# A change to a kernel

A Trainium2 kernel in Tile for eight cores. Each change is traced through the code before it is run; then its result is given, and at the end why.

## The inputs

From the reference program:

~~~python
kernel_name = 'mk_adaln_d1_jaxref_r8_d82fc0'
~~~

The reference program's inputs, by name, type and shape, before any split over the cores:

~~~text
L0_attn_x: bfloat16 [8, 1024, 128]
L0_attn_W1: bfloat16 [128, 128]
L0_attn_b1: bfloat16 [128]
L0_attn_W2: bfloat16 [128, 16]
L0_attn_b2: bfloat16 [16]
L0_attn_W3: bfloat16 [128, 16]
L0_attn_b3: bfloat16 [16]
L0_attn_Wl1: bfloat16 [128, 128]
L0_attn_bl1: bfloat16 [128]
L0_attn_Wl2: bfloat16 [128, 128]
L0_attn_bl2: bfloat16 [128]
L0_attn_Wf1: bfloat16 [256, 128]
L0_attn_bf1: bfloat16 [128]
L0_attn_Wf2: bfloat16 [128, 128]
L0_attn_bf2: bfloat16 [128]
L0_attn_state_init: bfloat16 [1, 128, 16]
L0_attn_A: bfloat16 [128, 16]
L0_ffn_W1: bfloat16 [8, 128, 512]
L0_ffn_b1: bfloat16 [8, 512]
L0_ffn_W2: bfloat16 [8, 512, 128]
L0_ffn_b2: bfloat16 [8, 128]
L0_ffn_Wr: bfloat16 [128, 8]
L0_ffn_br: bfloat16 [8]
L0_c: bfloat16 [8, 128]
L0_wmod: bfloat16 [128, 768]
~~~

## The kernel

This version passes the check below. Parts that the changes do not touch are left out, as marked.

~~~python
from concourse import bass, mybir
BF = mybir.dt.bfloat16
F16 = mybir.dt.float16
F32 = mybir.dt.float32
I32 = mybir.dt.int32
ACT = mybir.ActivationFunctionType
ALU = mybir.AluOpType
AX = mybir.AxisListType
ET = mybir.EngineType
NJ = 4
T = NJ * 128
TH = T // 2
POOL_PAIRS = ((0, 1, 2, 3, 4, 5, 6), (0, 1, 2, 3, 4, 5, 6, 7))
# ... lines 14 to 21 stand in the diff
def run(gen):
    while True:
        try:
            next(gen)
        except StopIteration as e:
            return e.value
def weave(main, fill, ratio, skip=0):
    res = [None, None]
    alive = [True, True]
    def step(k, g):
        if alive[k]:
            try:
                next(g)
            except StopIteration as e:
                res[k], alive[k] = e.value, False
    n, acc = 0, 0.0
    while alive[0]:
        step(0, main)
        n += 1
        if n > skip:
            acc += ratio
            while acc >= 1:
                step(1, fill)
                acc -= 1
    while alive[1]:
        step(1, fill)
    return res
def kernel(tc, ins, outs):
    nc = tc.nc
    out = outs[0]
    V, S, G, PE = nc.vector, nc.scalar, nc.gpsimd, nc.tensor
    P = lambda k: ins["L0_attn_" + k]
    F = lambda k: ins["L0_ffn_" + k]
    from contextlib import ExitStack
    with ExitStack() as st:
        cp = st.enter_context(tc.sbuf_pool(name="const", bufs=1))
        wp = st.enter_context(tc.sbuf_pool(name="work", bufs=2))
        pp = st.enter_context(tc.psum_pool(name="ps", bufs=1))
        st.enter_context(tc.manual_schedule(engines={ET.PE, ET.Activation, ET.DVE, ET.Pool, ET.SP}))
        def mm_tile(dt=F32, name="mm"):
            return pp.tile([128, 512], dt, name=name, tag="mm", bufs=3)
        def load(name, ap, shape, eng, dt=BF):
            t = cp.tile(shape, dt, name="w_" + name)
            eng.dma_start(out=t[:], in_=ap)
            return t
        colh = cp.tile([128, 6], BF, name="colh")
        nc.scalar.dma_start(out=colh[:, 0:1], in_=ins["L0_c"][:, :].rearrange("o k -> k o"))
        S.preload_act_table_set("natural_log_exp_and_others")
        xt_ = cp.tile([128, 8, 128], BF, name="x_in")
# ... lines 71 to 78 left out
        nc.sync.dma_start(out=xt_[:, 4:8, :], in_=xv[:, 4:8, :])
        io_f = cp.tile([128, 128], F32, name="io_f")
        G.iota(io_f[:], [[1, 128]], base=0, channel_multiplier=-1, allow_small_or_imprecise_dtypes=True)
        for i, k in ((1, "bl1"), (2, "bl2"), (3, "bf1"), (5, "b1")):
            nc.gpsimd.dma_start(out=colh[:, i:i + 1], in_=P(k)[:].unsqueeze(1))
        A = load("A", P("A")[:, :], [128, 16], nc.gpsimd)
        nc.gpsimd.dma_start(out=colh[:, 4:5], in_=P("bf2")[:].unsqueeze(1))
        Ar = load("Ar", P("A")[:, :].rearrange("(c e) n -> c (e n)", e=8), [16, 128], nc.gpsimd)
        h0r = load("h0", P("state_init")[0, :, :].rearrange("(c e) n -> c (e n)", e=8), [16, 128], nc.gpsimd)
        W3a = load("W3a", P("W3")[:, :], [128, 16], nc.gpsimd)
        W2a = load("W2a", P("W2")[:, :], [128, 16], nc.gpsimd)
        rows = cp.tile([2, 128], BF, name="rows")
        for i, k in enumerate(("b2", "b3")):
            nc.sync.dma_start(
                out=rows[i:i + 1, :].rearrange("o (a n) -> o a n", a=8),
                in_=P(k)[:].unsqueeze(0).unsqueeze(0).to_broadcast([1, 8, 16]))
        Wr = load("Wr", F("Wr")[:, :], [128, 8], nc.sync)
        br = load("br", F("br")[:].unsqueeze(0).to_broadcast([128, 8]), [128, 8], nc.sync)
        b1p = cp.tile([128, 512], BF, name="b1p")
        b2p = cp.tile([128, 128], BF, name="b2p")
        warm = cp.tile([128, 512], F16, name="warm")
        V.memset(warm[:], 0.0)
        eps = cp.tile([128, 1], F32, name="eps")
        V.memset(eps[:], 1e-5)
        identb = cp.tile([128, 128], BF, name="identb")
        V.tensor_scalar(identb[:], io_f[:], 0.0, None, op0=ALU.is_equal)
        ident = cp.tile([128, 128], F16, name="ident")
        V.tensor_scalar(ident[:], io_f[:], 0.0, None, op0=ALU.is_equal)
        eighth = cp.tile([128, 128], F16, name="eighth")
        V.memset(eighth[:], 0.125)
        wps = pp.tile([128, 512], F32, name="wps", tag="po", bufs=1)
        def heat(n):
            for _ in range(n):
                PE.matmul(wps[:], lhsT=warm[:, 0:128], rhs=warm[:], start=True, stop=True)
        io_j = cp.tile([128, 8], F32, name="io_j")
        G.iota(io_j[:], [[-16, 8]], base=0, channel_multiplier=1, allow_small_or_imprecise_dtypes=True)
        rev8 = cp.tile([128, 8], F32, name="rev8")
# ... lines 116 to 121 stand in the diff
            for j in range(NJ):
                V.bn_stats(bs[:, j, :], src[:, j, :])
            for j in range(NJ):
                V.bn_aggr(mv[:, j, :], bs[:, j, :])
            return mv
        def ln_rstd(mv, tag):
            lv = wp.tile([128, NJ], F32, name="lv" + tag, tag="lv")
            S.activation(lv[:], mv[:, :, 1], ACT.Ln, bias=eps[:])
            r = wp.tile([128, NJ], F32, name="r" + tag, tag="ln_r")
            S.activation(r[:], lv[:], ACT.Exp, scale=-0.5)
            return r
        def ln_rstd_v(mv, tag):
            v = wp.tile([128, NJ], F32, name="v" + tag, tag="ln_v")
            V.tensor_scalar(v[:], mv[:, :, 1], 1e-5, None, op0=ALU.add)
            yi = wp.tile([128, NJ], I32, name="yi" + tag, tag="ln_yi")
            V.tensor_scalar(yi[:], v[:].bitcast(I32), 1, None, op0=ALU.logical_shift_right)
            V.tensor_scalar(yi[:], yi[:], -1.0, float(0x5F3759DF), op0=ALU.mult, op1=ALU.add)
            y = yi[:].bitcast(F32)
            t = wp.tile([128, NJ], F32, name="t" + tag, tag="ln_t")
            r = wp.tile([128, NJ], F32, name="r" + tag, tag="ln_r")
            for it in range(2):
                V.tensor_tensor(t[:], y, y, op=ALU.mult)
                V.tensor_tensor(t[:], t[:], v[:], op=ALU.mult)
                V.tensor_scalar(t[:], t[:], -0.5, 1.5, op0=ALU.mult, op1=ALU.add)
                V.tensor_tensor(r[:], y, t[:], op=ALU.mult)
                y = r[:]
            return r
        def ln_apply(src, dst, mv, r, j):
            V.tensor_scalar(dst[:, j, :], src[:, j, :], mv[:, j, 0:1], r[:, j:j + 1],
                            op0=ALU.subtract, op1=ALU.mult)
        HV = [slice(0, TH), slice(TH, T)]
        class Ps:
            def __init__(self, split, dt=F32):
                self.t = [mm_tile(dt)]
                if split:
                    self.t.append(pp.tile([128, T], dt, name="z2", tag="z", bufs=4))
                self.parts = HV if split else [slice(0, T)]
            def items(self):
                return [(k, t[:, 0:h.stop - h.start], h) for k, (t, h) in enumerate(zip(self.t, self.parts))]
        def evac(dst, ps, bias, relu):
            for k, t, h in ps.items():
                if k == 1:
                    S.activation(dst[:, h], t, ACT.Relu if relu else ACT.Identity, bias=bias)
                elif relu:
                    V.tensor_scalar(dst[:, h], t, bias, 0.0, op0=ALU.add, op1=ALU.max)
                else:
                    V.tensor_scalar(dst[:, h], t, bias, None, op0=ALU.add)
        def mm(ps, lhsT, rhs, start=True, stop=True):
            for k, t, h in ps.items():
                PE.matmul(t, lhsT=lhsT, rhs=rhs[:, h], start=start, stop=stop)
        heat(9)
        xi0 = xt_[:, 0:NJ, :]
        col = cp.tile([128, 8], F32, name="col")
        V.tensor_copy(col[:, 0:1], colh[:, 0:1])
        cc, bl1, bl2, bf1, bf2, b1r = [col[:, i:i + 1] for i in range(6)]
        ce = cp.tile([128, 1], F32, name="ce")
        V.tensor_scalar(ce[:], cc, -1.0, 80.0, op0=ALU.mult, op1=ALU.min)
        S.activation(ce[:], ce[:], ACT.Exp)
        mvA = ln_stats(xi0, "a0")
        rA = ln_rstd(mvA, "a0")
        S.preload_act_table_set("exp_and_others")
        V.tensor_scalar(ce[:], ce[:], 1.0, None, op0=ALU.add)
        V.reciprocal(ce[:], ce[:])
        silu = cp.tile([128, 128], F16, name="silu")
        V.tensor_tensor(silu[:], ce[:].to_broadcast([128, 128]), cc.to_broadcast([128, 128]), op=ALU.mult)
        mps = mm_tile(F32, "mps")
        for k, m in enumerate((0, 1, 3, 4)):
            PE.matmul(mps[:, k:k + 1], lhsT=wmod[:, m * 128:(m + 1) * 128], rhs=silu[:, 0:1], start=True, stop=True,
                      skip_group_check=True)
        gps = mm_tile(F32, "gps")
        PE.matmul(gps[:, 0:128], lhsT=silu[:], rhs=wmod[:, 256:384], start=True, stop=True, skip_group_check=True)
        PE.matmul(gps[:, 128:256], lhsT=silu[:], rhs=wmod[:, 640:768], start=True, stop=True, skip_group_check=True)
        xnA = wp.tile([128, NJ, 128], F16, name="xnA", tag="xn")
        for j in range(NJ):
            ln_apply(xi0, xnA, mvA, rA, j)
        tpA = Ps(True, F16)
        for j in range(NJ):
            PE.transpose(tpA.t[j // 2][:, (j % 2) * 128:(j % 2) * 128 + 128], xnA[:, j, :], ident[:])
        modc = cp.tile([128, 2, 2], F32, name="modc")
        V.tensor_copy(modc[:, :, 0], mps[:, 0:4:2])
        V.tensor_scalar(modc[:, :, 1], mps[:, 1:4:2], 1.0, None, op0=ALU.add)
        sa, ca1, sb, cb1 = modc[:, 0, 0:1], modc[:, 0, 1:2], modc[:, 1, 0:1], modc[:, 1, 1:2]
        wT = mm_tile(BF, "wT")
        PE.transpose(wT[:, 0:128], Wf2[:], identb[:])
        Wf2T = cp.tile([128, 128], BF, name="Wf2T")
        W21 = cp.tile([128, 128], F16, name="W21")
        gs0 = cp.tile([128, 256], F32, name="gs0")
        b1c = cp.tile([128, 1], F32, name="b1c")
        gg = cp.tile([128, 256], F32, name="gg")
        ga_bc, gb_bc = gg[:, 0:128], gg[:, 128:256]
        diag_ga = cp.tile([128, 128], F16, name="diag_ga")
        H = cp.tile([128, 2, 16, 8], F16, name="H")
        sgn = cp.tile([128, 2, 16], F32, name="sgn")
        Zn = cp.tile([128, 128, 16], BF, name="Zn")
        Znf = Zn[:].rearrange("k j n -> k (j n)")
        W2rep = cp.tile([128, 128], BF, name="W2rep")
        W3rep = cp.tile([128, 128], BF, name="W3rep")
        na = cp.tile([128, 16], BF, name="na")
        def consts_z():
            a1 = cp.tile([128, 16], BF, name="a1")
            G.tensor_scalar(a1[:], A[:], 0.0, 2.0, op0=ALU.is_lt, op1=ALU.mult)
            G.tensor_scalar(a1[:], a1[:], -1.0, None, op0=ALU.add)
            G.tensor_tensor(na[:], a1[:], A[:], op=ALU.mult)
            for q in range(4):
                sl = slice(q * 32, q * 32 + 32)
                G.tensor_tensor(Zn[:, sl, :], identb[:, sl].unsqueeze(2).to_broadcast([128, 32, 16]),
                                na[:].unsqueeze(1).to_broadcast([128, 32, 16]), op=ALU.mult)
        def consts_w():
            G.tensor_copy(W3rep[:].rearrange("k (a n) -> k a n", a=8), W3a[:].unsqueeze(1).to_broadcast([128, 8, 16]))
            G.tensor_copy(W2rep[:].rearrange("k (a n) -> k a n", a=8), W2a[:].unsqueeze(1).to_broadcast([128, 8, 16]))
        rowc = cp.tile([128, 34], F32, name="rowc")
        b2c, b3c = rowc[:, 32:33], rowc[:, 33:34]
        def consts_p():
            cps = mm_tile(BF, "cps")
            PE.transpose(cps[:, 0:16], Ar[:], identb[0:16, 0:16])
            PE.transpose(cps[:, 16:32], h0r[:], identb[0:16, 0:16])
            PE.transpose(cps[:, 32:34], rows[:], identb[0:2, 0:2])
            S.activation(rowc[:], cps[:, 0:34], ACT.Copy)
        def consts_v():
            gsg = cp.tile([128, 256], F32, name="gsg")
            V.tensor_scalar(gsg[:], gs0[:], 0.0, 2.0, op0=ALU.is_ge, op1=ALU.mult)
            gab = cp.tile([128, 256], F32, name="gab")
            V.scalar_tensor_tensor(gab[:], gsg[:], -1.0, gs0[:], op0=ALU.add, op1=ALU.mult)
            V.tensor_scalar(gab[:], gab[:], 0.25, None, op0=ALU.max)
            V.scalar_tensor_tensor(gg[:], gsg[:], -1.0, gab[:], op0=ALU.add, op1=ALU.mult)
        def consts_g():
            G.tensor_scalar(sgn[:, 0, :], rowc[:, 0:16], 0.0, None, op0=ALU.is_ge)
            G.tensor_scalar(sgn[:, 1, :], rowc[:, 0:16], 0.0, None, op0=ALU.is_lt)
            mj0 = cp.tile([128, 8], F32, name="mj0")
            G.tensor_scalar(mj0[:], io_j[:], 0.0, None, op0=ALU.is_ge)
            maskj = cp.tile([128, 8], F32, name="maskj")
            G.tensor_scalar(maskj[:], io_j[:], 15.0, None, op0=ALU.is_le)
            G.tensor_tensor(maskj[:], maskj[:], mj0[:], op=ALU.mult)
            G.tensor_tensor(diag_ga[:], ident[:], ga_bc, op=ALU.mult)
            Hm = cp.tile([128, 16, 8], F32, name="Hm")
            G.tensor_tensor(Hm[:], rowc[:, 16:32].unsqueeze(2).to_broadcast([128, 16, 8]),
                            maskj[:].unsqueeze(1).to_broadcast([128, 16, 8]), op=ALU.mult)
            G.tensor_tensor(Hm[:], Hm[:], ga_bc.rearrange("p (c j) -> p c j", c=16), op=ALU.mult)
            G.tensor_tensor(H[:], Hm[:].unsqueeze(1).to_broadcast([128, 2, 16, 8]),
                            sgn[:].unsqueeze(3).to_broadcast([128, 2, 16, 8]), op=ALU.mult)
        def modulate(dst, tp, scale, bias):
            for k, t, h in tp.items():
                if k == 1:
                    S.activation(dst[:, h], t, ACT.Identity, bias=bias, scale=scale)
                else:
                    V.tensor_scalar(dst[:, h], t, scale, bias, op0=ALU.mult, op1=ALU.add)
        def front(i, box, tp, split, table, hooks=(), side=None):
            hT = wp.tile([128, T], F16, name="hT")
            modulate(hT, tp, ca1, sa)
            if split:
                V.tensor_copy(col[:, 1:6], colh[:, 1:6])
                S.activation(Wf2T[:], wT[:, 0:128], ACT.Copy)
                S.activation(gs0[:], gps[:, 0:256], ACT.Copy)
            yield
            ps = Ps(split)
            mm(ps, Wl1[:], hT)
            psf = Ps(split)
            mm(psf, Wf1[:, 0, :], hT, True, False)
            l1 = wp.tile([128, T], F16, name="l1")
            evac(l1, ps, bl1, True)
            yield
            ps = Ps(split)
            mm(ps, Wl2[:], l1)
            l2 = wp.tile([128, T], F16, name="l2")
            if table:
                for k, t, h in ps.items():
                    S.activation(l2[:, h], t, ACT.Tanh, bias=bl2)
                S.preload_act_table_set("natural_log_exp_and_others")
            else:
                yt = wp.tile([128, T], F32, name="yt")
                V.tensor_scalar(yt[:], ps.t[0][:], bl2, 40.0, op0=ALU.add, op1=ALU.min)
                yield
                next(side)
                yield
                S.activation(yt[:], yt[:], ACT.Exp, scale=2.0)
                S.activation(yt[:], yt[:], ACT.Ln, bias=1.0)
                yield
                S.activation(yt[:], yt[:], ACT.Exp, scale=-1.0)
                V.tensor_scalar(l2[:], yt[:], -2.0, 1.0, op0=ALU.mult, op1=ALU.add)
            for hook in hooks:
                hook()
            if split:
                w21 = mm_tile(F32, "w21")
                PE.matmul(w21[:, 0:128], lhsT=Wf2T[:], rhs=W1a[:], start=True, stop=True)
                b21 = mm_tile(F32, "b21")
                PE.matmul(b21[:, 0:1], lhsT=W1a[:], rhs=colh[:, 4:5], start=True, stop=True)
                V.tensor_copy(W21[:], w21[:, 0:128])
                V.tensor_tensor(b1c[:], b21[:, 0:1], b1r, op=ALU.add)
            yield
            mm(psf, Wf1[:, 1, :], l2, False, True)
            f1 = wp.tile([128, T], F16, name="f1")
            evac(f1, psf, bf1, True)
            yield
            ps = Ps(split)
            mm(ps, W21[:], f1)
            yc = wp.tile([128, T], F32, name="yc")
            ex = wp.tile([128, T], F32, name="ex")
            de = wp.tile([128, T], F16, name="de")
            for k, t, h in ps.items():
                V.tensor_scalar(yc[:, h], t, b1c[:], 30.0, op0=ALU.add, op1=ALU.min)
            if not split:
                yield
                next(side)
                yield
            for k, t, h in ps.items():
                S.activation(ex[:, h], yc[:, h], ACT.Exp)
            for k, t, h in ps.items():
                S.activation(yc[:, h], ex[:, h], ACT.Ln, bias=1.0)
            psx = mm_tile(F32, "psx")
            PE.matmul(psx[:], lhsT=Wf2[:], rhs=f1[:], start=True, stop=True)
            if not split:
                yield
            for k, t, h in ps.items():
                V.scalar_tensor_tensor(de[:, h], t, b1c[:], yc[:, h], op0=ALU.add, op1=ALU.max)
            xt = wp.tile([128, T], F16, name="xt")
            if split:
                S.activation(xt[:], psx[:], ACT.Identity, bias=bf2)
            else:
                V.tensor_scalar(xt[:], psx[:], bf2, None, op0=ALU.add)
            box["f"][i] = (de, xt)
            yield
        def front_c(i, box):
            de, xt = box["f"][i]
            psc = mm_tile(F32, "psc")
            PE.matmul(psc[:], lhsT=W3rep[:], rhs=xt[:], start=True, stop=True)
            Cr = box["C"][i] = wp.tile([128, T], F16, name="Cr")
            V.tensor_scalar(Cr[:], psc[:], b3c, None, op0=ALU.add)
        def front_q(i, box):
            de, xt = box["f"][i]
            psb = mm_tile(F32, "psb")
            PE.matmul(psb[:], lhsT=W2rep[:], rhs=xt[:], start=True, stop=True)
            CB = wp.tile([128, T], F16, name="CB")
            V.scalar_tensor_tensor(CB[:], psb[:], b2c, box["C"][i][:], op0=ALU.add, op1=ALU.mult)
            q = wp.tile([128, T], F16, name="q")
            V.tensor_tensor(q[:], xt[:], de[:], op=ALU.mult)
            yield
            pcb = mm_tile(F32, "pcb")
            PE.matmul(pcb[:], lhsT=eighth[:], rhs=CB[:], start=True, stop=True)
            qc = box["q"][i] = wp.tile([128, T], F16, name="qc")
            V.tensor_tensor(qc[:], pcb[:], q[:], op=ALU.mult)
            yield
        def attention(box):
            po, Es, gcs = {}, {}, {}
            def outs_(q):
                i, p = divmod(q, 8)
                if p == 0:
                    po[i] = pp.tile([128, NJ, 128], F32, name="po", tag="po", bufs=1)
                for k in range(2):
                    for s in range(2):
                        c = p * 2 + s
                        for j in range(NJ):
                            PE.matmul(po[i][:, j, c * 8:(c + 1) * 8], lhsT=gcs[q][k][:, s, j * 128:(j + 1) * 128],
                                      rhs=H[:, k, c, :], start=(c == 0 and j == 0 and k == 0), stop=False,
                                      skip_group_check=True)
                if p == 7:
                    for j in range(NJ):
                        PE.matmul(po[i][:, j, :], lhsT=box["q"][i][:, j * 128:(j + 1) * 128], rhs=diag_ga[:],
                                  start=False, stop=True, skip_group_check=True)
                    box["po"][i] = po[i]
            zs = {}
            def z_(q):
                i, p = divmod(q, 8)
                for s in range(2):
                    c = p * 2 + s
                    z = pp.tile([128, T], F32, name="z", tag="z", bufs=4)
                    PE.matmul(z[:], lhsT=Znf[:, c * 128:(c + 1) * 128], rhs=box["f"][i][0][:], start=True, stop=True)
                    zs[c + 16 * i] = z
            def weigh(q, k, src):
                i, p = divmod(q, 8)
                gc = wp.tile([128, 2, T], F16, name=f"gc{k}", bufs=5)
                eng = G if k == 0 and p in POOL_PAIRS[i] else V
                eng.tensor_tensor(gc[:], src[:], box["C"][i][:].unsqueeze(1).to_broadcast([128, 2, T]), op=ALU.mult)
                gcs.setdefault(q, {})[k] = gc
            z_(0)
            for q in range(16 + 3):
                if q == 15:
                    box["z"] = True
                if q + 1 < 16:
                    while box["f"][(q + 1) // 8] is None:
                        yield
                    z_(q + 1)
                if q < 16:
                    E = Es[q] = wp.tile([128, 2, T], F16, name="E", bufs=6)
                    for s in range(2):
                        S.activation(E[:, s, :], zs.pop(q * 2 + s)[:], ACT.Exp)
                yield
                if 1 <= q <= 16:
                    g = wp.tile([128, 2, T], F16, name="g", bufs=4)
                    S.activation(g[:], Es[q - 1][:], ACT.Exp, scale=-1.0, bias=1.0)
                    weigh(q - 1, 0, Es[q - 1])
                    weigh(q - 1, 1, g)
                for k in OUTS.get(q, ()):
                    outs_(k)
                yield
            while not box["l1"]:
                yield
            for k in range(12, 16):
# ... lines 419 to 425 stand in the diff
            yield
            if i == 0:
                yield
                r = ln_rstd(mv, "b")
# ... lines 430 to 436 stand in the diff
                yield
            tp = Ps(False, F16)
            for j in range(NJ):
                PE.transpose(tp.t[0][:, j * 128:(j + 1) * 128], xn[:, j, :], ident[:])
            h2T = wp.tile([128, T], F16, name="h2T")
            modulate(h2T, tp, cb1, sb)
            yield
            lp = mm_tile(F32, "lp")
            for j in range(NJ):
                PE.matmul(lp[:, j * 8:(j + 1) * 8], lhsT=h2T[:, j * 128:(j + 1) * 128], rhs=Wr[:], start=True, stop=True,
                          skip_group_check=True)
            yield
            lg = wp.tile([128, NJ, 8], F32, name="lg")
            V.tensor_tensor(lg[:], lp[:, 0:NJ * 8].rearrange("p (j e) -> p j e", j=NJ),
                            br[:].unsqueeze(1).to_broadcast([128, NJ, 8]), op=ALU.add)
            mx = wp.tile([128, NJ], F32, name="mx")
# ... lines 453 to 492 stand in the diff
                S.activation(u[:], lg[:], ACT.Tanh, scale=0.5)
                d = wp.tile([128, NJ, 8], F32, name="ud")
                V.tensor_scalar(d[:], u[:], -1.0, 1.0, op0=ALU.mult, op1=ALU.add)
                V.reciprocal(d[:], d[:])
                V.scalar_tensor_tensor(u[:], u[:], 1.0, d[:], op0=ALU.add, op1=ALU.mult)
            else:
                S.activation(u[:], lg[:], ACT.Exp)
            gate = wp.tile([128, NJ], F32, name="gate")
# ... lines 501 to 554 stand in the diff
            inc = cc_.remote_dma_broadcast_einops(every[k][:], ob[:].rearrange("p j d -> p (j d)"), remote_sem=cc_.sems[k],
                                                  repeat="R p f -> S p R f")
            cc_.wait_inc(cc_.sems[k], inc, acquire=[every[k][:]])
        def store(k):
            j0, n = PARTS[k]
            for h in range(2):
                rs = slice(4 * h, 4 * h + 4)
                (nc.sync, nc.scalar if k == 2 else nc.sync)[h].dma_start(
                    out=out[rs, :, :].rearrange("r (p j) d -> p r (j d)", j=8)[:, :, j0 * 128:(j0 + n) * 128],
                    in_=every[k][:, rs, :])
        consts_z()
        consts_w()
        G.memset(b1p[:], 0.0)
        G.memset(b2p[:], 0.0)
        W1s = load("W1s", F("W1")[:, :, :].rearrange("e k f -> k e f"), [128, 8, 512], nc.sync)
        W2s = load("W2s", F("W2")[:, :, :].rearrange("e (k c) d -> k e (c d)", c=4), [128, 8, 512], nc.sync)
        nc.sync.dma_start(out=b1p[0:8, :], in_=F("b1")[:, :])
        nc.sync.dma_start(out=b2p[0:8, :], in_=F("b2")[:, :])
        box = {"l1": False, "z": False, "outs": False, "f": [None, None], "C": [None, None], "q": [None, None], "po": [None, None]}
        xiB = xt_[:, NJ:2 * NJ, :]
        xnB = wp.tile([128, NJ, 128], F16, name="xnB", tag="xn")
        mvB = []
        fa = front(0, box, tpA, True, True, (lambda: mvB.append(ln_stats(xiB, "a1")),))
        for k in range(4):
            next(fa)
            heat(1)
            if k == 2:
                consts_p()
        run(fa)
        rB = ln_rstd(mvB[0], "a1")
        def ln_b():
            for j in range(NJ):
# ... lines 587 to 592 stand in the diff
            for j in range(NJ):
                PE.transpose(tp.t[0][:, j * 128:(j + 1) * 128], xnB[:, j, :], ident[:])
            front_c(0, box)
            yield
            yield from front(1, box, tp, False, False, (), front_q(0, box))
            front_c(1, box)
            yield
# ... lines 600 to 656 stand in the diff
        store(1)
        run(g2)
        send(2, obB[1])
        store(2)
~~~

## The check

Each version is built for the chip and then run in the instruction-level simulator with its race detector on. The run must end, and the outputs must be finite and agree with the reference within bounds. A version can fail by a data race, a semaphore race, a deadlock, NaN or inf, wrong values, a read of memory that it has not written, or a refusal by the build. The simulator fills memory that was never written with NaN and refuses most reads of bytes that still belong to an earlier tile. Tile gives a tile its slot at its first write; tiles of one tag take their slots in the order in which the code first writes them, while other ready work may be reordered; a deadlock over slots is found when the kernel is built. The race detector takes semaphore waits and drains, with what follows from them, as order. Queue order serves between TensorE's matmuls and transposes, except in the row-tile case below; on another engine it does not order a compute instruction's write after an earlier compute instruction's read, whatever the distance. It also counts as data races, when nothing orders them, two engines on one PSUM bank and 32-partition quadrant, reads included; two matmuls from different row tiles of one tiling mode into one bank and quadrant; and two Pool instructions in which different Q7 cores both read or both write the same 16 partitions, the cores being counted from each operand's start partition. A wait on an engine's compute instruction covers its earlier compute instructions. Most reads of SBUF or PSUM bytes last written under another tensor's name are refused, padding included.

## Change 1, to the kernel above

~~~diff
--- before.py
+++ after.py
@@ -14,8 +14,7 @@
 OUTS = {q: (q - 3,) for q in range(3, 19)}
 OUTS[9], OUTS[10] = (6, 7), ()
 OUTS[15], OUTS[16], OUTS[17], OUTS[18] = (), (), (), ()
-MASK_POOL = ((), (5, 6, 7))
-MASK_ORDER = ((0, 1, 2, 3, 4, 5, 6, 7), (5, 0, 6, 1, 2, 7, 3, 4))
+NB = 11
 def input_shard_spec():
     m = ("core_a", "core_b", "hbm")
     return {"L0_attn_x": (m, None, None), "L0_c": (m, None)}
@@ -116,6 +115,37 @@
         G.iota(rev8[:], [[-1, 8]], base=8, channel_multiplier=0, allow_small_or_imprecise_dtypes=True)
         rev_p = cp.tile([128, 1], F32, name="rev_p")
         G.iota(rev_p[:], [[0, 1]], base=8, channel_multiplier=-1, allow_small_or_imprecise_dtypes=True)
+        ones = cp.tile([128, 128], F16, name="ones")
+        upper = cp.tile([128, 128], F16, name="upper")
+        thr = cp.tile([32, 1], F32, name="thr")
+        Lc = cp.tile([32, 2, 8], F16, name="Lc")
+        io512 = cp.tile([128, T], F16, name="io512")
+        slotid = cp.tile([128, NB], F32, name="slotid")
+        iob = cp.tile([8, 3], F32, name="iob")
+        iob128 = cp.tile([8, 3], F32, name="iob128")
+        ioe = cp.tile([8, 8], F32, name="ioe")
+        pidx = cp.tile([8, 1], F32, name="pidx")
+        h2s = [cp.tile([128, T + 128], F16, name=f"h2s{i}") for i in range(2)]
+        def consts_sort():
+            def iota(ap, pat, base, cm):
+                G.iota(ap, pat, base=base, channel_multiplier=cm, allow_small_or_imprecise_dtypes=True)
+            ti = cp.tile([32, 1], I32, name="ti")
+            iota(ti[:], [[0, 1]], 0, 1)
+            lf = cp.tile([32, 2, 8], F32, name="lf")
+            iota(lf[:], [[4, 2], [4, 8]], 0, -1)
+            iota(io512[:], [[1, T]], 0, 0)
+            iota(slotid[:], [[128, NB]], -1024, 1)
+            iota(iob[:], [[1, 3]], 0, 0)
+            iota(iob128[:], [[128, 3]], 128, 0)
+            iota(ioe[:], [[1, 8]], 0, 0)
+            iota(pidx[:], [[0, 1]], 0, 1)
+            G.memset(ones[:], 1.0)
+            for t in h2s:
+                G.memset(t[:, T:T + 128], 0.0)
+            V.tensor_scalar(ti[:], ti[:], 3, None, op0=ALU.bitwise_and)
+            V.tensor_scalar(thr[:], ti[:], 128.0, 128.0, op0=ALU.mult, op1=ALU.add)
+            V.tensor_scalar(Lc[:], lf[:], 0.0, None, op0=ALU.is_gt)
+            V.tensor_scalar(upper[:], io_f[:], 0.0, None, op0=ALU.is_gt)
         def ln_stats(src, tag):
             bs = wp.tile([128, NJ, 6], F32, name="bs" + tag, tag="bs")
             mv = wp.tile([128, NJ, 2], F32, name="mv" + tag, tag="mv")
@@ -419,7 +449,7 @@
                 outs_(k)
             box["outs"] = True
             yield
-        def route(i, po, on_mask=None):
+        def route(i, po):
             x2 = wp.tile([128, NJ, 128], F32, name="x2")
             V.tensor_tensor(x2[:], po[:], xt_[:, i * NJ:(i + 1) * NJ, :], op=ALU.add)
             mv = ln_stats(x2, "b")
@@ -430,7 +460,7 @@
                 yield
             else:
                 r = ln_rstd_v(mv, "b")
-            xn = wp.tile([128, NJ, 128], F16, name="xn2", tag="xn")
+            xn = wp.tile([128, NJ, 128], F16, name="xn2")
             for j in range(NJ):
                 ln_apply(x2, xn, mv, r, j)
             if i == 1:
@@ -453,40 +483,98 @@
             V.tensor_reduce(mx[:], lg[:], axis=AX.X, op=ALU.max)
             V.tensor_tensor(lg[:], lg[:], mx[:].unsqueeze(2).to_broadcast([128, NJ, 8]), op=ALU.subtract)
             w8 = wp.tile([128, NJ, 8], F32, name="w8")
-            V.scalar_tensor_tensor(w8[:], lg[:], 0.0, rev8[:].unsqueeze(1).to_broadcast([128, NJ, 8]),
-                                   op0=ALU.is_ge, op1=ALU.mult)
-            lab = wp.tile([128, NJ], F16, name="lab")
+            r8 = rev8[:].unsqueeze(1).to_broadcast([128, NJ, 8])
+            V.scalar_tensor_tensor(w8[:], lg[:], 0.0, r8, op0=ALU.is_ge, op1=ALU.mult)
+            lab = wp.tile([128, NJ], F32, name="lab")
             V.tensor_reduce(lab[:], w8[:], axis=AX.X, op=ALU.max)
+            labx = lab[:].unsqueeze(2).to_broadcast([128, NJ, 8])
+            oh = wp.tile([128, NJ, 8], F16, name="oh")
+            V.tensor_tensor(oh[:], w8[:], labx, op=ALU.is_equal)
+            ol = wp.tile([128, NJ, 8], F16, name="ol")
+            V.tensor_tensor(ol[:], labx, r8, op=ALU.is_gt)
+            yield
+            cn = mm_tile(F32, "cn")
+            pl = cn[:, 0:64].rearrange("p (a j e) -> p a j e", a=2, j=NJ)
+            def count(o, w, x):
+                PE.matmul(o, lhsT=w, rhs=x, start=False, stop=False, skip_group_check=True)
+            for a in range(2):
+                PE.matmul(pl[:, a], lhsT=upper[:], rhs=oh[:], start=(a == 0), stop=False, skip_group_check=True)
+            for k in range(1, NJ):
+                for a in range(2):
+                    count(pl[:, a, k:NJ, :], ones[:], oh[:, 0:NJ - k, :])
+            for k in range(NJ):
+                count(pl[:, 0], ones[:], ol[:, k, :].unsqueeze(1).to_broadcast([128, NJ, 8]))
+            for k in range(NJ):
+                count(cn[0:32, 64:65], oh[:, k, :].unsqueeze(2).to_broadcast([128, 8, 4]), ones[:, 0:1])
+            yield
+            pr = wp.tile([128, 2, NJ, 8], F32, name="pr")
+            V.tensor_tensor(pr[:], pl, oh[:].unsqueeze(1).to_broadcast([128, 2, NJ, 8]), op=ALU.mult)
+            pos = wp.tile([128, 2, NJ], F32, name="pos")
+            V.tensor_reduce(pos[:], pr[:], axis=AX.X, op=ALU.add)
+            t32 = wp.tile([32, 1], F16, name="t32")
+            V.tensor_tensor(t32[:], cn[0:32, 64:65], thr[:], op=ALU.is_gt)
+            perm = wp.tile([128, NJ, T], F16, name="perm")
+            for j in range(NJ):
+                V.tensor_scalar(perm[:, j, :], io512[:], pos[:, 0, j:j + 1], None, op0=ALU.is_equal)
+            base = wp.tile([1, 8], I32, name="base")
+            V.tensor_copy(base[:], cn[0:1, 0:8])
+            yield
+            PE.matmul(cn[:, 72:88], lhsT=t32[:].to_broadcast([32, 128]), rhs=Lc[:], start=False, stop=True,
+                      skip_group_check=True)
+            xs = mm_tile(F32, "xs")
+            for j in range(NJ):
+                PE.matmul(xs[:], lhsT=xn[:, j, :], rhs=perm[:, j, :], start=(j == 0), stop=(j == NJ - 1))
+            if i == 0:
+                V.tensor_scalar(h2s[i][:, 0:T], xs[:], cb1, sb, op0=ALU.mult, op1=ALU.add)
+            else:
+                S.activation(h2s[i][:, 0:T], xs[:], ACT.Identity, bias=sb, scale=cb1)
+            ov = wp.tile([128, 2, 8], F32, name="ov")
+            V.tensor_copy(ov[:], cn[:, 72:88].rearrange("p (a e) -> p a e", a=2))
+            c3 = wp.tile([8, 3, 8], F32, name="c3")
+            V.tensor_tensor(c3[:], ov[0:8, 1, :].unsqueeze(1).to_broadcast([8, 3, 8]),
+                            iob[:].unsqueeze(2).to_broadcast([8, 3, 8]), op=ALU.is_le)
+            eb = wp.tile([8, 3], F32, name="eb")
+            V.tensor_reduce(eb[:], c3[:], axis=AX.X, op=ALU.add)
+            ebi = wp.tile([1, 3], I32, name="ebi")
+            V.tensor_scalar(ebi[:], eb[0:1, :], 7.0, None, op0=ALU.min)
+            ohb = wp.tile([8, 3], F16, name="ohb")
+            V.tensor_scalar(ohb[:], eb[:], pidx[:], None, op0=ALU.is_equal)
+            o3 = wp.tile([1, 3, 8], F32, name="o3")
+            V.tensor_tensor(o3[:], eb[0:1, :].unsqueeze(2).to_broadcast([1, 3, 8]),
+                            ioe[0:1, :].unsqueeze(1).to_broadcast([1, 3, 8]), op=ALU.is_equal)
+            g8 = wp.tile([1, 8], F32, name="g8")
+            V.scalar_tensor_tensor(g8[:], ov[0:1, 0, :], -128.0, cn[0:1, 0:8], op0=ALU.mult, op1=ALU.add)
+            V.tensor_tensor(o3[:], o3[:], g8[:].unsqueeze(1).to_broadcast([1, 3, 8]), op=ALU.mult)
+            st3 = wp.tile([1, 3], F32, name="st3")
+            V.tensor_reduce(st3[:], o3[:], axis=AX.X, op=ALU.add)
+            sti = wp.tile([1, 3], I32, name="sti")
+            V.tensor_tensor(sti[:], st3[:], iob128[0:1, :], op=ALU.add)
+            yield
+            po_ = wp.tile([128, NJ, 8], F32, name="po_")
+            V.tensor_tensor(po_[:], oh[:], ov[:, 0, :].unsqueeze(1).to_broadcast([128, NJ, 8]), op=ALU.mult)
+            ovx = wp.tile([128, NJ], F32, name="ovx")
+            V.tensor_reduce(ovx[:], po_[:], axis=AX.X, op=ALU.add)
+            V.tensor_tensor(ovx[:], ovx[:], lab[:], op=ALU.add)
+            isov = wp.tile([128, NJ], F32, name="isov")
+            V.tensor_scalar(isov[:], pos[:, 1, :], 128.0, None, op0=ALU.is_ge)
+            V.scalar_tensor_tensor(ovx[:], ovx[:], -1.0, isov[:], op0=ALU.add, op1=ALU.mult)
+            V.tensor_tensor(ovx[:], ovx[:], lab[:], op=ALU.subtract)
+            slot = wp.tile([128, NJ], F16, name="slot")
+            V.scalar_tensor_tensor(slot[:], ovx[:], 128.0, pos[:, 1, :], op0=ALU.mult, op1=ALU.add)
             yield
             bp = mm_tile(F32, "bp")
             for j in range(NJ):
-                PE.matmul(bp[:, j * 128:(j + 1) * 128], lhsT=lab[:, j:j + 1].to_broadcast([128, 128]), rhs=ident[:],
+                PE.matmul(bp[:, j * 128:(j + 1) * 128], lhsT=slot[:, j:j + 1].to_broadcast([128, 128]), rhs=ident[:],
                           start=True, stop=True, skip_group_check=True)
-            lrow = wp.tile([128, T], F16, name="lrow")
-            V.tensor_copy(lrow[:], bp[:])
-            hm = wp.tile([128, 8, T], F16, name="hm")
-            order = MASK_ORDER[i]
-            mk = {}
-            def compare(n):
-                if n < 8:
-                    mk[n] = wp.tile([128, T], F16, name="mk", bufs=5)
-                    V.tensor_scalar(mk[n][:], lrow[:], float(8 - order[n]), None, op0=ALU.is_equal)
-            compare(0)
-            for n, e in enumerate(order):
-                compare(n + 1)
-                (G if e in MASK_POOL[i] else V).tensor_tensor(hm[:, e, :], mk[n][:], h2T[:], op=ALU.mult)
-                if on_mask is not None and n > 0:
-                    on_mask(order[n - 1], hm)
-                if n % 2 or on_mask is not None:
+            prow = wp.tile([128, T], F16, name="prow")
+            V.tensor_copy(prow[:], bp[:])
+            permT = wp.tile([128, NB, T], F16, name="permT")
+            for b in range(NB):
+                V.tensor_scalar(permT[:, b, :], prow[:], slotid[:, b:b + 1], None, op0=ALU.is_equal)
+                if b % 4 == 3:
                     yield
-            ohT = wp.tile([128, T], F16, name="ohT")
-            V.tensor_scalar(ohT[:], lrow[:], rev_p[:], None, op0=ALU.is_equal)
-            oh = wp.tile([128, NJ, 8], F32, name="oh")
-            V.tensor_tensor(oh[:], w8[:], lab[:].unsqueeze(2).to_broadcast([128, NJ, 8]), op=ALU.is_equal)
-            if on_mask is not None:
-                on_mask(order[7], hm)
-            yield
-            return x2, lg, oh, ohT, hm
+            yield
+            return dict(i=i, x2=x2, lg=lg, base=base, ebi=ebi, sti=sti, ohb=ohb, permT=permT)
         def gate_of(lg, by_tanh):
             u = wp.tile([128, NJ, 8], F32, name="u")
             if by_tanh:
@@ -501,54 +589,67 @@
             V.tensor_reduce(gate[:], u[:], axis=AX.X, op=ALU.add)
             V.reciprocal(gate[:], gate[:])
             return gate
-        def l1_mm(f, ohT, hm):
-            lp = mm_tile(F32, "l1p")
-            for n, e in enumerate((0, 1, 2, 3, 4, 5, 6, 7)):
-                PE.matmul(lp[:], lhsT=W1s[:, e, :].rearrange("k (n c) -> k c n", c=4)[:, f, :], rhs=hm[:, e, :],
-                          start=(n == 0), stop=False)
-                if n % 3 == 2:
-                    yield
-            PE.matmul(lp[:], lhsT=b1p[:].rearrange("k (n c) -> k c n", c=4)[:, f, :], rhs=ohT[:], start=False, stop=True)
-            yield
-            return lp
-        def l2_tile(j, hid, oh, ohT, gate, x2, ob_j, on_act, eng):
-            zm = wp.tile([128, 8, 128], F16, name="zm", bufs=3)
-            zs = [pp.tile([128, T], F32, name="z", tag="z", bufs=4) for _ in range(2)]
-            for h in range(2):
-                for f in range(4):
-                    PE.matmul(zs[h][:].rearrange("p (e d) -> p e d", e=4), lhsT=hid[:, f, j * 128:(j + 1) * 128],
-                              rhs=W2s[:, h * 4:(h + 1) * 4, f * 128:(f + 1) * 128], start=(f == 0), stop=(f == 3))
-                zv = zs[h][:].rearrange("p (e d) -> p e d", e=4)
-                if h not in on_act:
-                    V.tensor_tensor(zm[:, 0:4, :], zv, oh[:, j, 0:4].unsqueeze(2).to_broadcast([128, 4, 128]), op=ALU.mult)
-                else:
-                    for e in range(4):
-                        S.activation(zm[:, 4 * h + e, :], zv[:, e, :], ACT.Copy, scale=oh[:, j, 4 * h + e:4 * h + e + 1])
-                yield
-            rp = mm_tile(F32, "rp")
-            o = rp[:, 0:128]
-            PE.matmul(o, lhsT=ohT[:, j * 128:(j + 1) * 128], rhs=b2p[:], start=True, stop=False)
-            for e in range(8):
-                PE.matmul(o, lhsT=ident[:], rhs=zm[:, e, :], start=False, stop=(e == 7))
-            o1 = wp.tile([128, 128], F32, name="o1")
-            V.scalar_tensor_tensor(o1[:], o, gate[:, j:j + 1], gb_bc, op0=ALU.mult, op1=ALU.mult)
-            eng.tensor_tensor(ob_j, o1[:], x2[:, j, :], op=ALU.add)
-        def l2(hid, oh, ohT, gate, x2, ob, on_act, eng, tight):
-            prev = None
-            for j in range(NJ):
-                t = l2_tile(j, hid, oh, ohT, gate, x2, ob[j][0][:, ob[j][1], :], on_act, eng)
-                next(t)
-                if tight and prev is not None:
-                    run(prev)
-                    yield
-                next(t)
-                if not tight:
-                    if prev is not None:
-                        run(prev)
-                    yield
-                prev = t
-            run(prev)
-            yield
+        def loads(rt):
+            def get(t, hi, why):
+                return nc.values_load_multi_w_load_instructions(t, engines=(ET.PE,), min_val=0, max_val=hi,
+                                                                skip_runtime_bounds_check_because=why)[1]
+            first = get(rt["base"][:], T, "a count of the piece's tokens")
+            first3 = get(rt["sti"][:], T, "a place in the piece, or 128 to 384 for an empty block")
+            expert3 = get(rt["ebi"][:], 7, "clamped to 7, a sum of comparisons")
+            rt["first"] = list(first) + list(first3)
+            rt["expert3"] = list(expert3)
+        def hot(rt, b):
+            o = identb[0:8, b:b + 1] if b < 8 else rt["ohb"][:, b - 8:b - 7]
+            return o.to_broadcast([8, 128])
+        def weights(W, rt, b, cols):
+            if b < 8:
+                return W[:, b, cols]
+            return W[:, bass.ds(rt["expert3"][b - 8], 1), cols].rearrange("k o f -> k (o f)")
+        def l1_block(rt, b, ps):
+            x = h2s[rt["i"]][:, bass.ds(rt["first"][b], 128)]
+            for f in range(4):
+                o = ps[:, f * 128:(f + 1) * 128]
+                PE.matmul(o, lhsT=weights(W1s, rt, b, slice(f, 512, 4)), rhs=x, start=True, stop=False, skip_group_check=True)
+                PE.matmul(o, lhsT=b1p[0:8, f:512:4], rhs=hot(rt, b), start=False, stop=True, skip_group_check=True)
+        def gelu_block(rt, b, ps):
+            hid = wp.tile([128, 512], F16, name="hid", bufs=6)
+            S.activation(hid[:], ps[:], ACT.Gelu)
+            rt.setdefault("hid", {})[b] = hid
+        def l2_block(rt, b):
+            if b % 4 == 0:
+                rt["y"] = mm_tile(F32, "y")
+            o = rt["y"][:, (b % 4) * 128:(b % 4) * 128 + 128]
+            for f in range(4):
+                PE.matmul(o, lhsT=rt["hid"][b][:, f * 128:(f + 1) * 128],
+                          rhs=weights(W2s, rt, b, slice(f * 128, (f + 1) * 128)), start=(f == 0), stop=False,
+                          skip_group_check=True)
+            PE.matmul(o, lhsT=hot(rt, b), rhs=b2p[0:8, :], start=False, stop=True, skip_group_check=True)
+            if b % 4 == 3 or b == NB - 1:
+                n = (b % 4 + 1) * 128
+                ys = wp.tile([128, 512], F16, name="ys", bufs=4)
+                V.tensor_copy(ys[:, 0:n], rt["y"][:, 0:n])
+                rt.setdefault("ys", []).append(ys)
+        def blocks(rt, pre):
+            for b in range(NB + 2):
+                if b < NB:
+                    if b >= len(pre):
+                        ps = pp.tile([128, T], F32, name="z", tag="z", bufs=4)
+                        l1_block(rt, b, ps)
+                        gelu_block(rt, b, ps)
+                if b >= 2:
+                    l2_block(rt, b - 2)
+                yield
+        def unsort(rt, gate, ob, eng):
+            rp = pp.tile([128, NJ, 128], F32, name="rp", tag="po", bufs=1)
+            for j in range(NJ):
+                for b in range(NB):
+                    PE.matmul(rp[:, j, :], lhsT=rt["permT"][:, b, j * 128:(j + 1) * 128],
+                              rhs=rt["ys"][b // 4][:, (b % 4) * 128:(b % 4) * 128 + 128], start=(b == 0), stop=(b == NB - 1),
+                              skip_group_check=True)
+                o1 = wp.tile([128, 128], F32, name="o1")
+                V.scalar_tensor_tensor(o1[:], rp[:, j, :], gate[:, j:j + 1], gb_bc, op0=ALU.mult, op1=ALU.mult)
+                eng.tensor_tensor(ob[j][0][:, ob[j][1], :], o1[:], rt["x2"][:, j, :], op=ALU.add)
+                yield
         PARTS = ((0, NJ), (NJ, 2), (NJ + 2, 2))
         every = [cp.tile([128, 8, n * 128], BF, name=f"every{j0}") for j0, n in PARTS]
         def send(k, ob):
@@ -587,6 +688,7 @@
                 ln_apply(xiB, xnB, mvB[0], rB, j)
         ln_b()
         consts_v()
+        consts_sort()
         consts_g()
         def fill():
             tp = Ps(False, F16)
@@ -600,57 +702,37 @@
             yield from front_q(1, box)
             while box["po"][0] is None:
                 yield
+            rt = yield from route(0, box["po"][0])
+            box["gate"] = gate_of(rt["lg"], False)
+            while not box["z"]:
+                yield
+            loads(rt)
             pre = []
-            def l1_expert(e, hm):
-                if not pre:
-                    pre.extend(mm_tile(F32, "l1p") for _ in range(3))
-                for f in range(3):
-                    PE.matmul(pre[f][:], lhsT=W1s[:, e, :].rearrange("k (n c) -> k c n", c=4)[:, f, :], rhs=hm[:, e, :],
-                              start=(e == 0), stop=False)
-            todo = []
-            rg = route(0, box["po"][0], lambda e, hm: todo.append((e, hm)))
-            while True:
-                try:
-                    next(rg)
-                except StopIteration as ex_:
-                    rt = ex_.value
-                    break
-                if box["z"]:
-                    while todo:
-                        l1_expert(*todo.pop(0))
-                yield
-            while not box["z"]:
-                yield
-            while todo:
-                l1_expert(*todo.pop(0))
-            box["gate"] = gate_of(rt[1], False)
-            for f in range(3):
-                PE.matmul(pre[f][:], lhsT=b1p[:].rearrange("k (n c) -> k c n", c=4)[:, f, :], rhs=rt[3][:],
-                          start=False, stop=True)
+            for b in range(3):
+                pre.append(mm_tile(F32, "l1p"))
+                l1_block(rt, b, pre[b])
             box["l1"] = True
             return rt, pre
         _, (rtA, preA) = weave(attention(box), fill(), 1)
         cc_ = st.enter_context(tc.collective(replica_groups=[list(range(8))], shared_outs=[e[:] for e in every], sems=3))
-        hidA = wp.tile([128, 4, T], F16, name="hid")
         S.preload_act_table_set("gelu_and_others")
         S_r = route(1, box["po"][1])
         next(S_r)
         next(S_r)
-        for f in range(3):
-            S.activation(hidA[:, f, :], preA[f][:], ACT.Gelu)
-        lp3 = run(l1_mm(3, rtA[3], rtA[4]))
-        S.activation(hidA[:, 3, :], lp3[:], ACT.Gelu)
+        for b in range(3):
+            gelu_block(rtA, b, preA[b])
         obA = wp.tile([128, NJ, 128], BF, name="ob")
-        _, rtB = weave(l2(hidA, rtA[2], rtA[3], box["gate"], rtA[0], [(obA, j) for j in range(NJ)], (0, 1), G, False), S_r, 2, 1)
+        def ffnA():
+            yield from blocks(rtA, preA)
+            yield from unsort(rtA, box["gate"], [(obA, j) for j in range(NJ)], G)
+        _, rtB = weave(ffnA(), S_r, 0.7, 1)
         send(0, obA)
-        hidB = wp.tile([128, 4, T], F16, name="hid")
-        for f in range(4):
-            lp = run(l1_mm(f, rtB[3], rtB[4]))
-            S.activation(hidB[:, f, :], lp[:], ACT.Gelu)
+        loads(rtB)
+        run(blocks(rtB, ()))
         store(0)
-        gateB = gate_of(rtB[1], True)
+        gateB = gate_of(rtB["lg"], True)
         obB = [wp.tile([128, n, 128], BF, name=f"obB{k}") for k, (_, n) in enumerate(PARTS[1:])]
-        g2 = l2(hidB, rtB[2], rtB[3], gateB, rtB[0], [(obB[0], 0), (obB[0], 1), (obB[1], 0), (obB[1], 1)], (1,), V, True)
+        g2 = unsort(rtB, gateB, [(obB[0], 0), (obB[0], 1), (obB[1], 0), (obB[1], 1)], V)
         next(g2)
         next(g2)
         send(1, obB[0])
~~~

### Trace

1. The hunks in order.
 - Constants: `MASK_POOL` and `MASK_ORDER` go, `NB = 11` comes.
 - `consts_sort`: tables `ones`, `upper`, `thr`, `Lc`, `io512`, `slotid`, `iob*`, `ioe`, `pidx`, and two `h2s` of 640 columns.
 - `route`: `xn` leaves tag "xn" and gets its own. One PSUM tile `cn` (tag mm) holds counts. `perm` sorts tokens, `permT` maps them back, and int tiles `base`, `ebi`, `sti` are new.
 - FFN: masked matmuls become 11 blocks of 128 tokens, with PE registers choosing token start and expert. `hid` has 6 bufs and `ys` 4; `rp` moves to tag "po".
 - Driver: `consts_sort()`, `loads`, three `pre` blocks, weave ratio 0.7.

2. Are the sort indices right? `io_f` is column minus partition, so `upper` is 1 where k < m, counting strictly earlier tokens. `count(pl[:, a, k:NJ, :], ones[:], oh[:, 0:NJ - k, :])` adds whole earlier tiles: j=0 gets none, j=3 gets tiles 2, 1, 0. `ol` is lab > 8-e, meaning an expert below e; its four sums go only into plane a=0. Plane 0 is therefore the sorted place, plane 1 the rank within the expert. On partition 0 with j=0 neither `upper` nor earlier tiles add, so `cn[0:1, 0:8]` is exactly the expert's start.

3. Do PSUM bits spoil `cn`? Only the first `upper` matmul has start=True. It has M=128, so it clears the bank in all four quadrants. Columns 32:64, 64:65 and 72:88 then meet clear bits and overwrite at first write. The Trainium skill's PSUM page says a matmul without first_mm overwrites where the bit is clear and adds where it is set. The M=32 count sets bits of column 64 in quadrant 0 only, and its four k passes add. Columns 72:88 are written once. Closed.

4. Can overflow exceed NB? Row p=4e+r tests count_e > 128(r+1). A count of 512 passes 128, 256 and 384, giving 3. Over all experts the sum of ceil(n/128)-1 cannot exceed 3 for 512 tokens, so 8+3=11 suffices. `lf` is 4a+4e-p, so `Lc` gives exclusive sums at a=0 and inclusive at a=1. `eb` counts inclusive sums <= b, which names the expert of overflow block b. An empty block gives 8: `ebi` clamps to 7, `ohb` is all zero and `st3` is 0.

5. Do slots match? Without overflow, slot = -128(8-e)+rank, which is row `rank` of block e in `slotid` (128b-1024+p). With overflow, ovx = ov+lab-1-lab = ov-1, so slot = 128(ov-1)+rank. Rank 128 lands at 128·ov, block 8+ov. `sti` = base-128·ov+128b+128 reads sorted rank 128 at b=ov. Range -1024 to 383 is exact in F16, as is `io512` up to 511. Closed.

6. Does a dynamic read leave `h2s` or meet unwritten bytes? The greatest start is 512, and 512+128=640 is the tile's width. Columns 512:640 are zeroed by `G.memset(t[:, T:T + 128], 0.0)`; columns 0:512 come from `xs`. Empty blocks start at 128 to 384. Extra tokens in a block yield finite rows that `permT` multiplies by zero.

7. Operands. `pr`, `t32` and `g8` each take one PSUM input; Pool touches none. `W1s[:, b, f:512:4]` gives hidden 4n+f, and `W2s` columns f·128 hold row 4k+f, so they pair. The dynamic slice has a middle size of 1: W1s has step 512 against 4·128, so it merges exactly; W2s merges a dimension of size 1, which needs no stride match in meaning. All matmul operands are 16-bit, and BF weights against F16 activations stood in the kernel before. `tensor_reduce` with add writes F32 only. `first` starts are F16 elements, so any value is element-aligned.

8. Does K=8 beside K=128 in one bank collide? `b1p[0:8, ...]` and `hot` start at partition 0, as does every short-K operand here, so no two matmuls sit at different row tiles of one mode. Each f group finishes before the next start=True clears bits; finished data stays. The same holds for `y` and `rp`.

9. Slots of tag mm, three bufs. In `route(0)` the order is tp, lp, cn, xs, bp, then three `pre`. Each earlier tile's last V read is issued before its slot is needed, and the attention generator writes only z and po.
 Two `next(S_r)` calls stop before tp as far as the printed lines show, so `gelu_block` frees `pre` first. Weave, main trip n: n=3 writes y0 and fill writes tp; n=4 lp; n=6 y0 is evacuated; n=7 y1 then cn; n=10 y1 is evacuated, then xs; n=11 y2; then bp near n=12. Live at the peak are y or its successor, cn and xs: three. y1, cn, xs, y2 and bp each find a slot whose last reader was issued earlier. No cycle.

10. Other tags. `rp` in "po" follows po[1], whose reader `x2` was issued at the first `next(S_r)`; the second `rp` follows V's reads of the first. `ys` are three per piece: the fifth waits for unsort A, which is earlier on PE. `hid` lags two blocks and at most 3 to 4 are live of 6. `x2`, `permT`, `ohb`, `base` have one use per piece with 2 bufs. V reads `rp[:, j]` while PE next writes j+1 in the same bank: the same tensor, so the tracker serializes the two engines.

11. Does `loads` deadlock or race? `fill` waits for box["z"], set at q=15, and attention's tail waits for box["l1"], set after `pre`. PE's register loads depend on V's `sti`, whose inputs were issued earlier. Piece B uses its other buffers. The loader's body and PE's register supply are not printed: 14 values per call cannot be bounded here.

12. Space. Gone: hm 16384, zm 6144, mk 5120, old hid 8192, lrow and ohT 4096, total 39936 bytes. New: permT 22528, perm 8192, hid 6144, ys 4096, prow and xn2 4096, h2s and other tables about 4300, total 49356. Growth with small tiles is near 12 KiB. With the large printed tags (gc 20 KiB, E 12, every 16, W1s and W2s 16, T-wide tiles about 36) the total stays within the 208 KiB limit.

13. Tables. Gate A uses Exp in the fill, before `preload_act_table_set("gelu_and_others")`. Later ScalarE work is Gelu, Identity and Tanh, the last by `gate_of(..., True)` as before.

14. Weighing. No index, bit, slot or ordering suspicion survives. The riskiest new access is `h2s[...][:, bass.ds(rt["first"][b], 128)]`, closed by the 640-column tile and its zeroed tail. What remains open is the builder's handling of register loads and the size-1 rearrange. The forecast is a pass.

Verdict before the run: it passes the check (chance of passing: 77 in 100).

### Result

The version was refused by the build.

~~~text
AssertionError: matmul: the stationary operand (lhsT) lowers to [[32, 128], [1, 8], [0, 4]], which must be a [K, M] pattern with exactly one free dimension (got 3 dims including the partition dim); slice or rearrange lhsT so its free dims merge (the compiler back end: "RHS AP can only have one free dimension")
~~~

## Why change 1 failed

Another version passed the same check. Against the failing version:

~~~diff
--- before.py
+++ after.py
@@ -117,8 +117,7 @@
         G.iota(rev_p[:], [[0, 1]], base=8, channel_multiplier=-1, allow_small_or_imprecise_dtypes=True)
         ones = cp.tile([128, 128], F16, name="ones")
         upper = cp.tile([128, 128], F16, name="upper")
-        thr = cp.tile([32, 1], F32, name="thr")
-        Lc = cp.tile([32, 2, 8], F16, name="Lc")
+        Lc = cp.tile([8, 2, 8], F16, name="Lc")
         io512 = cp.tile([128, T], F16, name="io512")
         slotid = cp.tile([128, NB], F32, name="slotid")
         iob = cp.tile([8, 3], F32, name="iob")
@@ -129,10 +128,8 @@
         def consts_sort():
             def iota(ap, pat, base, cm):
                 G.iota(ap, pat, base=base, channel_multiplier=cm, allow_small_or_imprecise_dtypes=True)
-            ti = cp.tile([32, 1], I32, name="ti")
-            iota(ti[:], [[0, 1]], 0, 1)
-            lf = cp.tile([32, 2, 8], F32, name="lf")
-            iota(lf[:], [[4, 2], [4, 8]], 0, -1)
+            lf = cp.tile([8, 2, 8], F32, name="lf")
+            iota(lf[:], [[1, 2], [1, 8]], 0, -1)
             iota(io512[:], [[1, T]], 0, 0)
             iota(slotid[:], [[128, NB]], -1024, 1)
             iota(iob[:], [[1, 3]], 0, 0)
@@ -142,8 +139,6 @@
             G.memset(ones[:], 1.0)
             for t in h2s:
                 G.memset(t[:, T:T + 128], 0.0)
-            V.tensor_scalar(ti[:], ti[:], 3, None, op0=ALU.bitwise_and)
-            V.tensor_scalar(thr[:], ti[:], 128.0, 128.0, op0=ALU.mult, op1=ALU.add)
             V.tensor_scalar(Lc[:], lf[:], 0.0, None, op0=ALU.is_gt)
             V.tensor_scalar(upper[:], io_f[:], 0.0, None, op0=ALU.is_gt)
         def ln_stats(src, tag):
@@ -505,21 +500,25 @@
             for k in range(NJ):
                 count(pl[:, 0], ones[:], ol[:, k, :].unsqueeze(1).to_broadcast([128, NJ, 8]))
             for k in range(NJ):
-                count(cn[0:32, 64:65], oh[:, k, :].unsqueeze(2).to_broadcast([128, 8, 4]), ones[:, 0:1])
+                count(cn[0:8, 64:65], oh[:, k, :], ones[:, 0:1])
             yield
             pr = wp.tile([128, 2, NJ, 8], F32, name="pr")
             V.tensor_tensor(pr[:], pl, oh[:].unsqueeze(1).to_broadcast([128, 2, NJ, 8]), op=ALU.mult)
             pos = wp.tile([128, 2, NJ], F32, name="pos")
             V.tensor_reduce(pos[:], pr[:], axis=AX.X, op=ALU.add)
-            t32 = wp.tile([32, 1], F16, name="t32")
-            V.tensor_tensor(t32[:], cn[0:32, 64:65], thr[:], op=ALU.is_gt)
+            t3 = wp.tile([8, 3], F32, name="t3")
+            V.tensor_tensor(t3[:], cn[0:8, 64:65].to_broadcast([8, 3]), iob128[:], op=ALU.is_gt)
+            t1 = wp.tile([8, 1], F32, name="t1")
+            V.tensor_reduce(t1[:], t3[:], axis=AX.X, op=ALU.add)
+            t1h = wp.tile([8, 1], F16, name="t1h")
+            V.tensor_copy(t1h[:], t1[:])
             perm = wp.tile([128, NJ, T], F16, name="perm")
             for j in range(NJ):
                 V.tensor_scalar(perm[:, j, :], io512[:], pos[:, 0, j:j + 1], None, op0=ALU.is_equal)
             base = wp.tile([1, 8], I32, name="base")
             V.tensor_copy(base[:], cn[0:1, 0:8])
             yield
-            PE.matmul(cn[:, 72:88], lhsT=t32[:].to_broadcast([32, 128]), rhs=Lc[:], start=False, stop=True,
+            PE.matmul(cn[:, 72:88], lhsT=t1h[:].to_broadcast([8, 128]), rhs=Lc[:], start=False, stop=True,
                       skip_group_check=True)
             xs = mm_tile(F32, "xs")
             for j in range(NJ):
~~~

The refused line is `count(cn[0:32, 64:65], oh[:, k, :].unsqueeze(2).to_broadcast([128, 8, 4]), ones[:, 0:1])`. `count` passes its second argument as `lhsT`. `oh` is `[128, NJ, 8]` in F16, so a partition row is 32 elements and `oh[:, k, :]` is 8 columns of step 1. Repeating each column four times adds an inner dimension of step 0 and count 4. The result is `[[32, 128], [1, 8], [0, 4]]`, exactly the pattern in the message. Steps 1×8 and 0×4 cannot merge into one stride, so two free dimensions remain. The deciding rule comes from the message: the stationary operand must be `[K, M]` with exactly one free dimension. The message names the pattern, and no other `lhsT` in the change lowers to it.

The other broadcast stationaries have a single free dimension: `t32[:].to_broadcast([32, 128])` is one column at step 0, and the same form on `t1h` was accepted in the version that passed. Broadcast `rhs` operands may keep more dimensions, as `ol[:, k, :].unsqueeze(1)...` does in the version that passed.

The repair uses `oh[:, k, :]` itself, M=8, and writes `cn[0:8, 64:65]`. The four thresholds per expert become three compares against `iob128` (128, 256, 384), summed into `t1h`; `Lc` shrinks to 8 rows. This cures the fault: the same overflow counts reach `cn[:, 72:88]`.

On a chip. The build refuses this version, so no program exists and nothing reaches a chip.

The trace in hindsight. Step 7 went wrong. It checked dtypes, PSUM inputs and the `W1s`/`W2s` slices and stated "All matmul operands are 16-bit", without writing out each new stationary operand's access pattern. It never visited `oh[:, k, :].unsqueeze(2).to_broadcast([128, 8, 4])`. Step 3 mentioned that matmul only as "The M=32 count" and assumed that 32 columns made from two dimensions were one legal M. Writing the pattern down, step 1 count 8 then step 0 count 4, would have shown two dimensions that cannot merge, on the operand whose other uses all have one. Step 14 then left this operand off its list of open points and forecast a pass.

Step 4's arithmetic was right, but the four-threshold layout it accepted was what the illegal operand served.

Step 12's numbers hold. Its list of removals leaves out the old `lab` and F32 `oh` tiles, which is immaterial here. Its new items add to 22528+8192+6144+4096+4096+4300 = 49356, as stated, giving growth of 9420 bytes before the new small tiles, such as `pr` and `po_`, which "near 12 KiB" counts in.

To carry over. When a change adds matmuls with broadcast or sliced stationary operands, write out the [step, count] list of every `lhsT` and check that its free dimensions merge into one; a broadcast that is fine as `rhs` can be refused as `lhsT`.
